# Split edge-pair image transfers, later table loads, and reordered store/reload and squares scheduling in a four-batch spectral block

A Trainium2 kernel in raw Bass, reviewed for correctness before it was run.

## The reference

~~~python
import numpy as np
import jax
import jax.numpy as jnp
def _softmax(x, axis=-1):
    return jax.nn.softmax(x, axis=axis)
def _gelu(x):
    return jax.nn.gelu(x, approximate=True)
def _silu(x):
    return jax.nn.silu(x)
def _sigmoid(x):
    return jax.nn.sigmoid(x)
def _layernorm(x, axis=-1, eps=1e-5):
    m = jnp.mean(x, axis=axis, keepdims=True)
    v = jnp.var(x, axis=axis, keepdims=True)
    return (x - m) / jnp.sqrt(v + eps)
def _scatter_add(tgt, idx, src, axis=0):
    return tgt.at[idx].add(src)
def _segment_sum(src, seg, n):
    return jax.ops.segment_sum(src, seg, n)
kernel_name = 'mk_conv_preact_d1_conv_nhwc256_173335'
def setup_inputs(seed: int = 0):
    np.random.seed(seed)
    _w = jnp.asarray
    def _rec_inputs():
        import jax
        import jax.numpy as jnp
        _gk = jax.random.key(seed)
        x = -0.0003929 + 0.9999 * jax.random.normal(jax.random.fold_in(_gk, 1), (4, 64, 256, 256), jnp.float32)
        return x
    x = _rec_inputs()
    def _L0_conv_setup():
        import jax, jax.numpy as jnp
        import numpy as np
        EPS = 1e-05
        SCALE = 4
        def _inorm(x, w, b):
            mu = x.mean(axis=(-2, -1), keepdims=True)
            var = x.var(axis=(-2, -1), keepdims=True)
            return (x - mu) / jnp.sqrt(var + EPS) * w[None, :, None, None] + b[None, :, None, None]
        def _cplx(w):
            return jax.lax.complex(w[..., 0], w[..., 1])
        def _spec_conv(x, w1, w2, out_hw, bias=None):
            B, Ci, H, W = x.shape
            xf = jnp.fft.rfft2(x, norm='forward')
            m1, m2 = (w1.shape[2], w1.shape[3])
            Ho, Wo = out_hw
            Co = w1.shape[1]
            top = jnp.einsum('bixy,ioxy->boxy', xf[:, :, :m1, :m2], w1)
            bot = jnp.einsum('bixy,ioxy->boxy', xf[:, :, H - m1:, :m2], w2)
            out_ft = jnp.zeros((B, Co, Ho, Wo // 2 + 1), dtype=xf.dtype)
            out_ft = out_ft.at[:, :, :m1, :m2].set(top)
            out_ft = out_ft.at[:, :, Ho - m1:, :m2].set(bot)
            y = jnp.fft.irfft2(out_ft, s=(Ho, Wo), norm='forward')
            if bias is not None:
                y = y + bias[None, :, None, None]
            return y
        def tno_forward(x, kw1, kw2, qw1, qw2, vw1, vw2, mix_w1, mix_w2, mix_bias, mix_skip_w, mix_skip_b, mix_norm_w, mix_norm_b, norm1_w, norm1_b, an_w, an_b, norm2_w, norm2_b, mon_w, mon_b):
            B, C, H, W = x.shape
            xa = x.reshape(B * C, 1, H, W)
            xa_n = _inorm(xa, norm1_w, norm1_b)
            hk, wk = (H // SCALE, W // SCALE)
            k = _spec_conv(xa_n, _cplx(kw1), _cplx(kw2), (hk, wk))
            q = _spec_conv(xa_n, _cplx(qw1), _cplx(qw2), (hk, wk))
            v = _spec_conv(xa_n, _cplx(vw1), _cplx(vw2), (H, W))
            q = q.reshape(B, C, hk * wk)[:, None]
            k = k.reshape(B, C, hk * wk)[:, None]
            v = v.reshape(B, C, H * W)[:, None]
            dprod = jnp.einsum('batd,basd->bats', q, k) * jnp.sqrt(jnp.float32(hk * wk))
            dprod = jax.nn.softmax(dprod, axis=-1)
            att = jnp.einsum('bats,basd->batd', dprod, v)
            att = att.reshape(B * C, 1, H, W)
            att = _inorm(att, an_w, an_b) + xa
            att_n = _inorm(att, norm2_w, norm2_b)
            mix = _spec_conv(att_n, _cplx(mix_w1), _cplx(mix_w2), (H, W), bias=mix_bias)
            skip = jnp.einsum('bihw,oi->bohw', att_n, mix_skip_w) + mix_skip_b[None, :, None, None]
            mixed = _inorm(mix + skip, mix_norm_w, mix_norm_b)
            out = _inorm(mixed, mon_w, mon_b) + att
            return out.reshape(B, C, H, W)
        key = jax.random.key(seed)
        ks = jax.random.split(key, 10)
        B, C, H, W = (4, 64, 256, 256)
        mk, mm = (8, 32)
        s = 0.02
        f32 = jnp.float32
        one = jnp.ones((1,), f32)
        zero = jnp.zeros((1,), f32)
        return {'x': jax.random.normal(ks[0], (B, C, H, W), f32), 'kw1': s * jax.random.normal(ks[1], (1, 1, mk, mk, 2), f32), 'kw2': s * jax.random.normal(ks[2], (1, 1, mk, mk, 2), f32), 'qw1': s * jax.random.normal(ks[3], (1, 1, mk, mk, 2), f32), 'qw2': s * jax.random.normal(ks[4], (1, 1, mk, mk, 2), f32), 'vw1': s * jax.random.normal(ks[5], (1, 1, mk, mk, 2), f32), 'vw2': s * jax.random.normal(ks[6], (1, 1, mk, mk, 2), f32), 'mix_w1': s * jax.random.normal(ks[7], (1, 1, mm, mm, 2), f32), 'mix_w2': s * jax.random.normal(ks[8], (1, 1, mm, mm, 2), f32), 'mix_bias': zero, 'mix_skip_w': jax.random.normal(ks[9], (1, 1), f32), 'mix_skip_b': zero, 'mix_norm_w': one, 'mix_norm_b': zero, 'norm1_w': one, 'norm1_b': zero, 'an_w': one, 'an_b': zero, 'norm2_w': one, 'norm2_b': zero, 'mon_w': one, 'mon_b': zero}
    _L0_conv_all = _L0_conv_setup()
    _L0_conv_in = {k: v for k, v in _L0_conv_all.items() if k in ('kw1', 'kw2', 'qw1', 'qw2', 'vw1', 'vw2', 'mix_w1', 'mix_w2', 'mix_bias', 'mix_skip_w', 'mix_skip_b', 'mix_norm_w', 'mix_norm_b', 'norm1_w', 'norm1_b', 'an_w', 'an_b', 'norm2_w', 'norm2_b', 'mon_w', 'mon_b', )}
    del _L0_conv_all
    return {
        "x": x,
        "L0_conv_kw1": _L0_conv_in["kw1"],
        "L0_conv_kw2": _L0_conv_in["kw2"],
        "L0_conv_qw1": _L0_conv_in["qw1"],
        "L0_conv_qw2": _L0_conv_in["qw2"],
        "L0_conv_vw1": _L0_conv_in["vw1"],
        "L0_conv_vw2": _L0_conv_in["vw2"],
        "L0_conv_mix_w1": _L0_conv_in["mix_w1"],
        "L0_conv_mix_w2": _L0_conv_in["mix_w2"],
        "L0_conv_mix_bias": _L0_conv_in["mix_bias"],
        "L0_conv_mix_skip_w": _L0_conv_in["mix_skip_w"],
        "L0_conv_mix_skip_b": _L0_conv_in["mix_skip_b"],
        "L0_conv_mix_norm_w": _L0_conv_in["mix_norm_w"],
        "L0_conv_mix_norm_b": _L0_conv_in["mix_norm_b"],
        "L0_conv_norm1_w": _L0_conv_in["norm1_w"],
        "L0_conv_norm1_b": _L0_conv_in["norm1_b"],
        "L0_conv_an_w": _L0_conv_in["an_w"],
        "L0_conv_an_b": _L0_conv_in["an_b"],
        "L0_conv_norm2_w": _L0_conv_in["norm2_w"],
        "L0_conv_norm2_b": _L0_conv_in["norm2_b"],
        "L0_conv_mon_w": _L0_conv_in["mon_w"],
        "L0_conv_mon_b": _L0_conv_in["mon_b"],
    }
def reference(x, L0_conv_kw1, L0_conv_kw2, L0_conv_qw1, L0_conv_qw2, L0_conv_vw1, L0_conv_vw2, L0_conv_mix_w1, L0_conv_mix_w2, L0_conv_mix_bias, L0_conv_mix_skip_w, L0_conv_mix_skip_b, L0_conv_mix_norm_w, L0_conv_mix_norm_b, L0_conv_norm1_w, L0_conv_norm1_b, L0_conv_an_w, L0_conv_an_b, L0_conv_norm2_w, L0_conv_norm2_b, L0_conv_mon_w, L0_conv_mon_b):
    import jax
    import jax.numpy as jnp
    def _L0_conv_ref(x, kw1, kw2, qw1, qw2, vw1, vw2, mix_w1, mix_w2, mix_bias, mix_skip_w, mix_skip_b, mix_norm_w, mix_norm_b, norm1_w, norm1_b, an_w, an_b, norm2_w, norm2_b, mon_w, mon_b):
        import jax, jax.numpy as jnp
        import numpy as np
        EPS = 1e-05
        SCALE = 4
        def _inorm(x, w, b):
            mu = x.mean(axis=(-2, -1), keepdims=True)
            var = x.var(axis=(-2, -1), keepdims=True)
            return (x - mu) / jnp.sqrt(var + EPS) * w[None, :, None, None] + b[None, :, None, None]
        def _cplx(w):
            return jax.lax.complex(w[..., 0], w[..., 1])
        def _spec_conv(x, w1, w2, out_hw, bias=None):
            B, Ci, H, W = x.shape
            xf = jnp.fft.rfft2(x, norm='forward')
            m1, m2 = (w1.shape[2], w1.shape[3])
            Ho, Wo = out_hw
            Co = w1.shape[1]
            top = jnp.einsum('bixy,ioxy->boxy', xf[:, :, :m1, :m2], w1)
            bot = jnp.einsum('bixy,ioxy->boxy', xf[:, :, H - m1:, :m2], w2)
            out_ft = jnp.zeros((B, Co, Ho, Wo // 2 + 1), dtype=xf.dtype)
            out_ft = out_ft.at[:, :, :m1, :m2].set(top)
            out_ft = out_ft.at[:, :, Ho - m1:, :m2].set(bot)
            y = jnp.fft.irfft2(out_ft, s=(Ho, Wo), norm='forward')
            if bias is not None:
                y = y + bias[None, :, None, None]
            return y
        def tno_forward(x, kw1, kw2, qw1, qw2, vw1, vw2, mix_w1, mix_w2, mix_bias, mix_skip_w, mix_skip_b, mix_norm_w, mix_norm_b, norm1_w, norm1_b, an_w, an_b, norm2_w, norm2_b, mon_w, mon_b):
            B, C, H, W = x.shape
            xa = x.reshape(B * C, 1, H, W)
            xa_n = _inorm(xa, norm1_w, norm1_b)
            hk, wk = (H // SCALE, W // SCALE)
            k = _spec_conv(xa_n, _cplx(kw1), _cplx(kw2), (hk, wk))
            q = _spec_conv(xa_n, _cplx(qw1), _cplx(qw2), (hk, wk))
            v = _spec_conv(xa_n, _cplx(vw1), _cplx(vw2), (H, W))
            q = q.reshape(B, C, hk * wk)[:, None]
            k = k.reshape(B, C, hk * wk)[:, None]
            v = v.reshape(B, C, H * W)[:, None]
            dprod = jnp.einsum('batd,basd->bats', q, k) * jnp.sqrt(jnp.float32(hk * wk))
            dprod = jax.nn.softmax(dprod, axis=-1)
            att = jnp.einsum('bats,basd->batd', dprod, v)
            att = att.reshape(B * C, 1, H, W)
            att = _inorm(att, an_w, an_b) + xa
            att_n = _inorm(att, norm2_w, norm2_b)
            mix = _spec_conv(att_n, _cplx(mix_w1), _cplx(mix_w2), (H, W), bias=mix_bias)
            skip = jnp.einsum('bihw,oi->bohw', att_n, mix_skip_w) + mix_skip_b[None, :, None, None]
            mixed = _inorm(mix + skip, mix_norm_w, mix_norm_b)
            out = _inorm(mixed, mon_w, mon_b) + att
            return out.reshape(B, C, H, W)
        return tno_forward(x, kw1, kw2, qw1, qw2, vw1, vw2, mix_w1, mix_w2, mix_bias, mix_skip_w, mix_skip_b, mix_norm_w, mix_norm_b, norm1_w, norm1_b, an_w, an_b, norm2_w, norm2_b, mon_w, mon_b)
    def _gn(v, G=32, eps=1e-5):
        B_, H_, W_, C_ = v.shape
        g = v.reshape(B_, H_, W_, G, C_ // G)
        m = jnp.mean(g, axis=(1, 2, 4), keepdims=True)
        s = jnp.var(g, axis=(1, 2, 4), keepdims=True)
        return ((g - m) / jnp.sqrt(s + eps)).reshape(v.shape)
    def _ln_c(v, eps=1e-6):
        m = jnp.mean(v, axis=-1, keepdims=True)
        s = jnp.var(v, axis=-1, keepdims=True)
        return (v - m) / jnp.sqrt(s + eps)
    def _ln_t(v, eps=1e-5):
        m = jnp.mean(v, axis=-1, keepdims=True)
        s = jnp.var(v, axis=-1, keepdims=True)
        return (v - m) / jnp.sqrt(s + eps)
    def _to_tokens(v):
        B_, H_, W_, C_ = v.shape
        return v.reshape(B_, H_ * W_, C_)
    def _from_tokens(t, like):
        return t.reshape(like.shape)
    x = x + _L0_conv_ref(_gn(x), L0_conv_kw1, L0_conv_kw2, L0_conv_qw1, L0_conv_qw2, L0_conv_vw1, L0_conv_vw2, L0_conv_mix_w1, L0_conv_mix_w2, L0_conv_mix_bias, L0_conv_mix_skip_w, L0_conv_mix_skip_b, L0_conv_mix_norm_w, L0_conv_mix_norm_b, L0_conv_norm1_w, L0_conv_norm1_b, L0_conv_an_w, L0_conv_an_b, L0_conv_norm2_w, L0_conv_norm2_b, L0_conv_mon_w, L0_conv_mon_b)
    return x
_drawn_inputs = setup_inputs
def setup_inputs(seed=0):
    import zlib
    import numpy as np
    out = dict(_drawn_inputs(seed))
    spreads = {}
    factors = {'L0_conv_kw1': 8.0, 'L0_conv_kw2': 8.0, 'L0_conv_qw1': 8.0, 'L0_conv_qw2': 8.0}
    for name, (base, spread) in spreads.items():
        noise = np.random.default_rng([zlib.crc32(name.encode()), seed]).standard_normal(out[name].shape)
        drawn = base * np.exp(spread * noise) if base else spread * noise
        out[name] = jnp.asarray(drawn.astype(out[name].dtype))
    for name, factor in factors.items():
        out[name] = (out[name] * factor).astype(out[name].dtype)
    return out
~~~

## The kernel before

This version passed the check below.

Parts that the change does not touch are left out, as marked.

~~~python
import numpy as np
from contextlib import ExitStack
import concourse.bass as bass
from concourse import mybir
B, IMGS, H, W = 4, 64, 256, 256
GROUPS, GW = 32, 8
HC = WC = 2
NU, NV = 64, 32
LU, LV = 17, 8
LOW = LU * LV
U0 = 8
PAIRS, QUADS, NG = IMGS // 2, IMGS // 4, IMGS // 8
TABLES = 15
LAG = 3
RING = 4
QRING = 8
SPLIT = 5
WARM = (2, 4)
PIECES = ((0, 2), (2, 2 * SPLIT), (2 * SPLIT, QUADS))
EPS = 1e-5
LOGIT_SCALE = float(64 * 64) * 64.0
SCALARS = 9
SC_N1W, SC_N1B, SC_AW, SC_N2W, SC_K, SC_MW, SC_OW, SC_AB, SC_OB = range(SCALARS)
U_ORDER = np.concatenate([np.arange(-8, 9), np.arange(9, 32), np.arange(-32, -8)])
def place(image):
    return 4 * (image // 4) + 2 * (image % 2) + image // 2 % 2
def tables():
    p = np.arange(128)
    u = U_ORDER
    ang = lambda a, b: 2 * np.pi * ((np.outer(a, b)) % 256) / 256
    fwd = np.zeros((128, HC, 2, NU))
    for a in range(HC):
        h = 2 * p + a
        fwd[:, a, 0], fwd[:, a, 1] = np.cos(ang(h, u)), np.sin(ang(h, u))
    gw = np.zeros((128, WC, 2, 3, NV))
    for c in range(WC):
        w = c * 128 + p
        co, si = np.cos(ang(w, np.arange(NV))), np.sin(ang(w, np.arange(NV)))
        gw[:, c, 0, 0], gw[:, c, 0, 1], gw[:, c, 0, 2] = co, -si, -co
        gw[:, c, 1, 0], gw[:, c, 1, 1], gw[:, c, 1, 2] = -si, -co, si
    gw /= H * W
    h = np.concatenate([2 * p, 2 * p + 1])
    inv_h = np.tile(np.stack([np.cos(ang(u, h)), -np.sin(ang(u, h))], 1), (2, 1, 1))
    v, w = np.arange(NV), np.arange(W)
    both = np.where(v == 0, 1, 2)[:, None]
    inv_w = np.tile(np.concatenate([both * np.cos(ang(v, w)), -both * np.sin(ang(v, w))]), (2, 1))
    stand = np.arange(IMGS)
    group_of = (p[:, None] // GW == np.arange(16)[None, :])
    side = (stand[:, None] // 2 % 2 == p[None, :] // 64)
    pair = (2 * (stand[:, None] // 4) + stand[:, None] % 2 == np.arange(PAIRS)[None, :])
    rows = np.stack([p % 64 != NV, p % 64 == 0, -1.0 * (p % 64 == NV), p % 64 != U0, p < 64, p >= 64]
                    + [p // 32 == i for i in range(4)], 1)
    f = lambda t: np.ascontiguousarray(t.reshape(t.shape[0], -1).astype(np.float32))
    return {"t_fwd": f(fwd), "t_w": f(gw), "t_inv_h": f(inv_h), "t_inv_w": f(inv_w),
            "t_group": f(group_of), "t_eye": f(np.eye(IMGS)), "t_side": f(side), "t_pair": f(pair),
            "t_rows": f(rows), "t_sel": f(p[:, None] % GROUPS == np.arange(GROUPS)[None, :])}
def spectral_block(nc, x, mix_re, mix_im, mix_mirror, low_w, low_mix, scalars,
                   t_fwd, t_w, t_inv_h, t_inv_w, t_group, t_eye, t_side, t_pair, t_rows, t_sel, out):
    F32 = mybir.dt.float32
    ALU = mybir.AluOpType
    ACT = mybir.ActivationFunctionType
    AX = mybir.AxisListType
    MUL, ADD, SUB = ALU.mult, ALU.add, ALU.subtract
    ctx = ExitStack()
    with ctx:
        def sb(name, shape, dt=F32):
            return ctx.enter_context(nc.sbuf_tensor(name, shape, dt))
        def sem(name):
            return ctx.enter_context(nc.semaphore(name))
        X = sb("X", [128, IMGS, HC, W])
        Y = sb("Y", [128, WC, 2, IMGS, NU])
        SQ = sb("SQ", [128, RING, HC * W])
        T = sb("T", [128, 4, W])
        QP = sb("QP", [128, QRING, GROUPS])
        FWD = sb("FWD", [128, HC, 128])
        GWT = sb("GWT", [128, WC, 2, 3, NV])
        GWR = sb("GWR", [128, WC, 2, 3, NV])
        INVH = sb("INVH", [128, 2, H])
        INVW = sb("INVW", [128, W])
        GROUP = sb("GROUP", [128, 16])
        EYE = sb("EYE", [IMGS, IMGS])
        SIDE = sb("SIDE", [IMGS, 128])
        PAIR = sb("PAIR", [IMGS, PAIRS])
        ROWS = sb("ROWS", [128, 10])
        SEL = sb("SEL", [128, GROUPS])
        ONES = sb("ONES", [128, 128])
        SC = sb("SC", [128, SCALARS])
        KK = sb("KK", [128, 6])
        LW = sb("LW", [IMGS, 3, 2, LOW])
        LM = sb("LM", [IMGS, 2, LOW])
        OLOW = sb("OLOW", [IMGS, LOW])
        MIX = sb("MIX", [128, 2, NV])
        OMEGA = sb("OMEGA", [128, NV])
        FP = sb("FP", [128, 32])
        SCL = sb("SCL", [128, PAIRS])
        BIA = sb("BIA", [128, PAIRS])
        C2 = sb("C2", [128, IMGS])
        ALPHA = sb("ALPHA", [128, 2, 8, GROUPS])
        STA = sb("STA", [IMGS, 64])
        MR = sb("MR", [128, 6, GROUPS])
        MW = sb("MW", [128, 3, WC])
        SUMS = sb("SUMS", [128, 3])
        IM = sb("IM", [IMGS, 36])
        Xf = X[:, :, :, :].rearrange("p i a w -> p i (a w)")
        S = Y[:, 0, 0, :, :].rearrange("p (q t j) n -> p q t j n", t=2, j=2)
        sqf = SQ[0:IMGS, :, :].rearrange("p a n -> p (a n)")
        low3 = lambda ap, r: ap.rearrange("p (r n) -> p r n", r=r)
        QKV = sqf[:, 0:6 * LOW].rearrange("p (n r k) -> p n r k", n=3, r=2)
        TMP = sqf[:, 6 * LOW:10 * LOW].rearrange("p (n r k) -> p n r k", n=2, r=2)
        XL = low3(sqf[:, 10 * LOW:12 * LOW], 2)
        AT = low3(sqf[:, 12 * LOW:15 * LOW], 3)
        tf = T[0:IMGS, :, :].rearrange("p a n -> p (a n)")
        PR = tf[:, 0:2 * IMGS].rearrange("p (n i) -> p n i", n=2)
        XL2 = tf[:, 128:128 + 2 * LOW]
        EARLY = tf[:, 400:528]
        XO = low3(tf[:, 400:400 + 2 * LOW], 2)
        OWN, TOT, PAD = (T[:, 2, :][:, 160 + 32 * 0:224], T[:, 3, 0:64], T[:, 3, 64:128])
        late = Y[0:IMGS, 1, 1, :, :].rearrange("p i u -> p (i u)")
        A, MA, D = (low3(late[:, 64 * i:64 * i + 2 * LOW], 2) for i in (16, 24, 32))
        EI = late[:, 64 * 32 + 2 * LOW:64 * 32 + 2 * LOW + IMGS]
        spare = Y[:, 0, 1, 20:24, :].rearrange("p i u -> p (i u)")
        RC, E2 = spare[0:IMGS, 0:96], spare[0:IMGS, 96:160]
        FPH = spare[:, 160:224]
        af = ALPHA[:, :, :, :].rearrange("p s i g -> p (s i g)")
        pow_of = lambda g: Y[:, 0, 1, 8 * g:8 * g + 4, :]
        weighted_of = lambda g: Y[:, 1, 0, 8 * g:8 * g + 8, :].rearrange("p (t i) u -> p t (i u)", t=2)
        MRE, MIM, MMIR = af[:, 0:NV], af[:, NV:2 * NV], af[:, 2 * NV:2 * NV + 2]
        QT = Y[:, 1, 1, 0:8, :]
        def bank(name):
            return ctx.enter_context(nc.psum_tensor(name, [128, 512], F32))
        psY = [bank(f"psY{i}") for i in range(2)]
        psT = [bank(f"psT{i}") for i in range(2)]
        psP = [bank(f"psP{i}") for i in range(3)]
        psB = bank("psB")
        psM = [psY[0], psY[1], psP[2]]
        psTot, psSta, psZ = psT[0], psB, psP
        psA, psQ = psT[1], psP[0]
        psS = psT[1][:, 480:496]
        load_done = [sem(f"load_done{q}") for q in range(PAIRS)]
        store_done = [sem(f"store_done{q}") for q in range(PAIRS)]
        fwd_in = sem("fwd_in")
        tables_in = sem("tables_in")
        setup_vec = sem("setup_vec")
        setup_pool = sem("setup_pool")
        setup_done = sem("setup_done")
        y_made = sem("y_made")
        y_kept = sem("y_kept")
        squared = sem("squared")
        q_summed = sem("q_summed")
        q_added = sem("q_added")
        link = sem("link")
        sums_made = sem("sums_made")
        totals_in = sem("totals_in")
        pad_made = sem("pad_made")
        totals_made = sem("totals_made")
        gvar_made = sem("gvar_made")
        groot_made = sem("groot_made")
        scaled_w = sem("scaled_w")
        z_made = sem("z_made")
        ivar_made = sem("ivar_made")
        iroot_made = sem("iroot_made")
        qk_ready = sem("qk_ready")
        qk_turned = sem("qk_turned")
        qk_kept = sem("qk_kept")
        logits_made = sem("logits_made")
        max_made = sem("max_made")
        exp_made = sem("exp_made")
        probs_made = sem("probs_made")
        probs_turned = sem("probs_turned")
        probs_kept = sem("probs_kept")
        att_made = sem("att_made")
        att_squared = sem("att_squared")
        att_kept = sem("att_kept")
        modes_made = sem("modes_made")
# ... lines 175 to 182 left out
        root_made = sem("root_made")
        coef_made = sem("coef_made")
        coef_spread = sem("coef_spread")
        scl_kept = sem("scl_kept")
        c2_kept = sem("c2_kept")
        d_made = sem("d_made")
        d_turned = sem("d_turned")
        d_added = sem("d_added")
        s_ready = sem("s_ready")
        alpha_made = sem("alpha_made")
        vector_alpha = sem("vector_alpha")
        x_scaled = sem("x_scaled")
        t_made = sem("t_made")
        t_kept = sem("t_kept")
        synth_made = sem("synth_made")
        out_made = sem("out_made")
        def by_vector(b, i):
            return b == B - 1 and i % 4 == 3 and i >= 16
        def scaled_by_pool(b, n):
            return 64 * b + n - (max(n // 4 - 4, 0) if b == B - 1 else 0)
        def second(b):
            return LAG if b < B - 1 else 1
        def out_bank(b, n):
            return (psP + [psB])[n % 4]
        def second_bank(b):
            return psY[1] if b < B - 1 else psY[0]
        def coef_bank(b, part):
            return second_bank(b) if part else psT[1]
        def low_bank(b, part):
            return second_bank(b) if part else psB
        def factors(n):
            q = n // 4 - 4
            return psY[1][:, GROUPS * q:GROUPS * q + 1] if q < 6 else psY[0][:, GROUPS * (q - 6):GROUPS * (q - 6) + 1]
        def over(ap, dims):
            return bass.AP(ap.tensor, ap.offset, [list(ap.ap[0])] + dims)
        x_v = x.rearrange("b c (p a) w -> b p c (a w)", a=HC)
        out_v = out.rearrange("b c (p a) w -> b p c (a w)", a=HC)
        block = ctx.enter_context(nc.Block())
        @block.sync
        def _(sp):
            def load(nb, q):
                sp.dma_start(Xf[:, 2 * q:2 * (q + 1), :],
                             x_v[nb, :, 2 * q:2 * (q + 1), :]).then_inc(load_done[q], 16)
            def store(b, q):
                sp.wait_ge(out_made, 64 * b + 2 * (q + 1))
                sp.dma_start(out_v[b, :, 2 * q:2 * (q + 1), :],
                             Xf[:, 2 * q:2 * (q + 1), :]).then_inc(store_done[q], 16)
            flat = lambda t: t.rearrange("p r n -> p (r n)")
            small = [(GWT[:, :, :, :, :].rearrange("p a b n v -> p (a b n v)"), t_w), (flat(INVH[:, :, :]), t_inv_h),
                     (INVW[:, :], t_inv_w), (GROUP[:, :], t_group), (EYE[:, :], t_eye), (SEL[:, :], t_sel),
                     (SIDE[:, :], t_side), (PAIR[:, :], t_pair), (ROWS[:, :], t_rows), (SC[:, :], scalars),
                     (MRE, mix_re), (MIM, mix_im), (MMIR, mix_mirror), (flat(LM[:, :, :]), low_mix),
                     (LW[:, :, :, :].rearrange("p n r k -> p (n r k)"), low_w)]
            sp.dma_start(FWD[:, :, :].rearrange("p a n -> p (a n)"), t_fwd).then_inc(fwd_in, 16)
            for q in range(PAIRS):
                load(0, q)
                for dst, src in small[5 * q - 5:5 * q] if q else ():
                    sp.dma_start(dst, src).then_inc(tables_in, 16)
            def batch(b, more):
                for q in range(PAIRS + 1):
                    if q < PAIRS:
                        store(b, q)
                    if more and q:
                        sp.wait_ge(store_done[q - 1], 16 * b + 16)
                        load(b + 1, q - 1)
            for b in range(B):
                batch(b, b < B - 1)
            for q in range(PAIRS):
                sp.wait_ge(store_done[q], 16 * B)
        @block.tensor
        def _(pe):
            mm = nc.tensor.matmul
            def forward(nb, p):
                pe.wait_ge(load_done[p], 16 * nb + 16)
                if not (isinstance(nb, int) and nb == 0 and p < 2):
                    pe.wait_ge(y_kept, 32 * nb + p - 1)
                for i in range(2):
                    for c in range(WC):
                        for a in range(HC):
                            last = mm(psY[p % 2][:, (2 * i + c) * 128:(2 * i + c + 1) * 128],
                                      X[:, 2 * p + i, a, c * 128:(c + 1) * 128], FWD[:, a, :],
                                      start=a == 0, stop=a == HC - 1)
                last.then_inc(y_made, 1)
            def add_squares(nb, k):
                if nb:
                    pe.wait_ge(t_kept, 32 * (nb - 1) + min(2 * (k + LAG + 1) + 2, 32))
                pe.wait_ge(q_summed, 64 * nb + 4 * k + 4)
                quad = QP[:, 4 * (k % 2):4 * (k % 2) + 4, :].rearrange("p i g -> p (i g)")
                mm(psS[:, k:k + 1], quad, ONES[:, 0:1], start=True, stop=True).then_inc(q_added, 1)
            def modes(b, q):
                g = q // 2
                if q % 2 == 0 and g >= 3:
                    pe.wait_ge(mode_weighted, 8 * b + g - 2)
                for jj in range(2):
                    col = 64 * (2 * (q % 2) + jj)
                    both = Y[:, :, :, 4 * q + 2 * jj:4 * q + 2 * jj + 2, :].rearrange("p c k h u -> p c k (h u)")
                    for c in range(WC):
                        for k in range(2):
                            last = mm(over(psM[g % 3][:, col:col + 1], [[256, 2], [1, 64]]), both[:, c, k, :],
                                      over(GWR[:, c, k, 0, 0:1], [[NV, 2], [1, 2 * NV]]),
                                      start=(c, k) == (0, 0), stop=(c, k) == (1, 1))
                if q % 2:
                    last.then_inc(modes_made, 1)
            def inverse_h(b, q):
                for n, (q0, q1) in enumerate(PIECES):
                    if q == q0:
                        pe.wait_ge(s_ready, 3 * b + n + 1)
                if q:
                    pe.wait_ge(t_kept, 32 * b + 2 * q)
                for part in range(2):
                    for h in range(2):
# ... lines 294 to 298 left out
            def inverse_w(b, s):
# ... lines 300 to 302 left out
                if s > 1:
                    pe.wait_ge(out_made, 64 * b + 2 * s - 2)
                for a in range(HC):
                    for i in range(2):
# ... lines 307 to 319 left out
            def turn_low(b, part):
                j0, j1 = (0, 4 * SPLIT) if part == 0 else (4 * SPLIT, 32)
                pe.wait_ge(d_made, 2 * b + part + 1)
                for r in range(2):
# ... lines 324 to 333 left out
            def attend(b):
# ... lines 335 to 343 left out
                for k, n in [(0, n) for n in range(1, 9)] + [(1, n) for n in range(1, 9)] + [(0, 0)]:
                    ps, col = psZ[k if n else 2], 64 * max(n - 1, 0)
                    if n == 0:
                        pe.wait_ge(scaled_w, 4 * b + 4)
# ... lines 348 to 354 left out
                for n in range(8):
                    o, size = (72, 64) if n // 4 else (0, 72)
                    src = QKV[:, (n % 4) // 2, n % 2, o:o + size]
                    last = nc.tensor.transpose(psQ[0:size, 64 * n:64 * (n + 1)], src, EYE[:, :])
                last.then_inc(qk_turned, 1)
                modes(b, 2)
# ... lines 361 to 382 left out
                modes(b, 2 * SPLIT + 5)
            def produce(b, more):
                for u in range(QUADS + (LAG if more else 0)):
                    new = more and u >= LAG
                    if new:
                        if u == LAG:
                            pe.wait_ge(mode_weighted, 8 * b + 8)
                        forward(b + 1, 2 * (u - LAG))
                        if u == LAG + 1:
                            pe.wait_ge(var_made, 2 * b + 2)
                        if u == LAG + 4:
                            pe.wait_ge(c2_kept, 2 * b + 2)
                        if u == LAG + 5:
                            pe.wait_ge(d_added, 6 * b + 6)
                        forward(b + 1, 2 * (u - LAG) + 1)
                    if new and u > LAG:
                        add_squares(b + 1, u - LAG - 1)
                    if u < QUADS:
                        inverse_w(b, 2 * u)
                        if u + 1 < QUADS:
                            inverse_h(b, u + 1)
                        if new and u in (LAG, LAG + 3, LAG + 4):
                            pe.wait_ge(y_kept, 32 * (b + 1) + 2 * (u - LAG) + 2)
                        if u == second(b):
                            energy(b, 1)
                        if u == second(b) + 3:
                            spread(b, 1)
                        if u == second(b) + 4:
                            turn_low(b, 1)
                        inverse_w(b, 2 * u + 1)
                if more:
                    add_squares(b + 1, QUADS - 1)
            pe.wait_ge(setup_vec, 1)
            for n in range(9):
                mm(psZ[0][:, 0:128], ONES[:, :], ONES[:, :], start=True, stop=True)
            pe.wait_ge(fwd_in, 16)
            for k in range(QUADS):
                forward(0, 2 * k)
                forward(0, 2 * k + 1)
                if k == 2:
                    pe.wait_ge(tables_in, 16 * TABLES)
                if k >= 2:
                    add_squares(0, k - 2)
            for k in range(QUADS - 2, QUADS):
                add_squares(0, k)
            pe.wait_ge(setup_done, 1)
            for b in range(B):
                attend(b)
                produce(b, b < B - 1)
        @block.scalar
        def _(act):
            def keep_y(nb, p):
                act.wait_ge(y_made, 32 * nb + p + 1)
                i0 = place(2 * p)
                nc.scalar.activation(Y[:, :, :, i0:i0 + 3:2, :].rearrange("p c k i u -> p i (c k) u"),
                                     psY[p % 2][:, :].rearrange("p (i n u) -> p i n u", i=2, u=NU), ACT.Copy)\
                    .then_inc(y_kept, 1)
            def square(nb, n):
                act.wait_ge(load_done[n // 2], 16 * nb + 16)
                if not (isinstance(nb, int) and nb == 0 and n < RING):
                    act.wait_ge(q_summed, 64 * nb + n - RING + 1)
                nc.scalar.activation(SQ[:, n % RING, :], Xf[:, n, :], ACT.Square).then_inc(squared, 1)
            def mode_powers(b, g):
                act.wait_ge(modes_made, 8 * b + g + 1)
                nc.scalar.activation(pow_of(g), psM[g % 3][:, 0:256].rearrange("p (j n) -> p j n", j=4),
                                     ACT.Square).then_inc(powers, 1)
            def turn(q0, q1, v1):
                nc.scalar.activation(S[:, q0:q1, 1, :, 0:v1], S[:, q0:q1, 0, :, NV:NV + v1], ACT.Copy)
                return nc.scalar.activation(S[:, q0:q1, 1, :, NV:NV + v1], S[:, q0:q1, 0, :, 0:v1], ACT.Copy, scale=-1.0)
            def turn_group(b, g):
                act.wait_ge(products, 8 * b + g + 1)
                turn(2 * g, 2 * g + 2, NV).then_inc(turned, 1)
            def keep_t(b, p):
                if p in (0, 4 * SPLIT):
                    act.wait_ge(scl_kept, 4 * b + (2 if p == 0 else 4))
                act.wait_ge(t_made, 16 * b + p // 2 + 1)
                if p >= 4:
                    act.wait_ge(synth_made, 64 * b + 2 * p - 6)
                nc.scalar.activation(T[:, p % 4, :], psT[p % 2][:, 0:H], ACT.Identity,
                                     bias=BIA[:, p:p + 1], scale=SCL[:, p:p + 1]).then_inc(t_kept, 1)
            def vector_alphas(b, part):
                if part == 0:
                    act.wait_ge(mode_weighted, 8 * b + 8)
                else:
                    act.wait_ge(d_added, 6 * b + 6)
                    act.wait_ge(powers, 8 * b + 8)
                for i in ((19, 23, 27, 31, 35, 39), (43, 47, 51, 55, 59, 63))[part]:
                    last = nc.scalar.activation(over(factors(i), [[1, GROUPS]]), MR[:, 5, :], ACT.Identity,
                                                bias=ONES[:, 0:1], scale=C2[:, place(i):place(i) + 1])
                last.then_inc(vector_alpha, 1)
            def root(b, part):
                act.wait_ge(var_made, 2 * b + part + 1)
                nc.scalar.activation(IM[:, 29:30], IM[:, 28:29], ACT.Sqrt).then_inc(root_made, 1)
            def low_piece(b, n):
                act.wait_ge(d_added, 6 * b + 2 * n + 2)
                turn(*PIECES[n], LV).then_inc(s_ready, 1)
            def attend(b):
                act.wait_ge(gvar_made, b + 1)
                nc.scalar.activation(MR[:, 4, :], MR[:, 3, :], ACT.Sqrt).then_inc(groot_made, 1)
                act.wait_ge(ivar_made, 3 * b + 1)
                nc.scalar.activation(IM[:, 5:6], IM[:, 4:5], ACT.Sqrt).then_inc(iroot_made, 1)
                mode_powers(b, 0)
                act.wait_ge(qk_turned, b + 1)
                for n in range(2):
                    size = (72, 64)[n]
                    nc.scalar.activation(QT[0:size, 4 * n:4 * n + 4, :].rearrange("p n i -> p (n i)"),
                                         psQ[0:size, 256 * n:256 * (n + 1)], ACT.Copy).then_inc(qk_kept, 1)
                act.wait_ge(max_made, b + 1)
                nc.scalar.activation(PR[:, 0, :], psB[0:IMGS, 256:320], ACT.Exp, bias=IM[:, 8:9],
                                     scale=LOGIT_SCALE, accum_out=IM[:, 9:10]).then_inc(exp_made, 1)
                mode_powers(b, 1)
                act.wait_ge(probs_turned, b + 1)
                nc.scalar.activation(PR[:, 1, :], psB[0:IMGS, 320:384], ACT.Copy).then_inc(probs_kept, 1)
                nc.scalar.activation(IM[:, 21:22], IM[:, 20:21], ACT.Sqrt)
                mode_powers(b, 2)
                act.wait_ge(att_made, b + 1)
                nc.scalar.activation(QKV[:, 0, :, :].rearrange("p r n -> p (r n)"), psA[0:IMGS, 0:2 * LOW], ACT.Square,
                                     accum_out=IM[:, 18:19])
# ... lines 501 to 504 left out
                for m in range(2):
                    act.wait_ge(ivar_made, 3 * b + 2 + m)
                    nc.scalar.activation(IM[:, 5 + 17 * m:6 + 17 * m], IM[:, 4:5], ACT.Sqrt).then_inc(iroot_made, 1)
                turn_group(b, 1)
# ... lines 509 to 519 left out
                turn_group(b, SPLIT)
            def produce(b, more):
                for u in range(QUADS + (LAG if more else 0)):
                    new = more and u >= LAG
                    if 0 < u < QUADS:
                        keep_t(b, 2 * u)
                        keep_t(b, 2 * u + 1)
                    if u == 0:
                        mode_powers(b, SPLIT + 2)
                    if not more and u in (2, second(b) + 5):
                        vector_alphas(b, int(u > 2))
                    if u in (second(b), second(b) + 1):
                        turn_group(b, SPLIT + 1 + u - second(b))
                    if u == second(b) + 4:
                        act.wait_ge(d_made, 2 * b + 2)
                    if u == second(b) + 5:
                        low_piece(b, 2)
                    if new:
                        for p in (2 * (u - LAG), 2 * (u - LAG) + 1):
                            square(b + 1, 2 * p)
                            square(b + 1, 2 * p + 1)
                            keep_y(b + 1, p)
                    if u == second(b) + 1:
                        root(b, 1)
            for p in range(PAIRS):
                square(0, 2 * p)
                square(0, 2 * p + 1)
# ... lines 547 to 551 left out
        def _(pool):
            P = nc.gpsimd
# ... lines 554 to 558 left out
            def table(out, a, s1, s2, op0, op1=None):
                return P.tensor_scalar(out, a, s1, s2, op0) if op1 is None else \
                    P.tensor_scalar(out, a, s1, s2, op0, op1)
            def scalar_tables():
# ... lines 563 to 642 left out
            def batch(b):
                for g in range(SPLIT + 1):
                    weigh(b, g)
                    add_products(b, g)
                behind = {2: SPLIT + 1, 8 if b < B - 1 else 3: SPLIT + 2}
                for g in range(NG):
                    if g in (0, SPLIT):
# ... lines 650 to 653 left out
                    for i in range(8 * g, 8 * g + 8):
                        if i == 4 * LAG + 12 and b < B - 1:
                            pool.wait_ge(coef_made, 2 * b + 2)
                        if i in behind:
# ... lines 658 to 661 left out
            pool.wait_ge(setup_vec, 3)
            pool.wait_ge(tables_in, 16 * TABLES)
            scalar_tables()
            mixer_tables()
# ... lines 666 to 669 left out
        def _(dve):
            V = nc.vector
# ... lines 672 to 681 left out
            def tt(out, a, b, op):
                return V.tensor_tensor(out, a, b, op)
            def ts(out, a, s1, s2, op0, op1=None):
                return V.tensor_scalar(out, a, s1, s2, op0) if op1 is None else \
                    V.tensor_scalar(out, a, s1, s2, op0, op1)
            def stt(out, a, s, b, op0, op1):
                return V.scalar_tensor_tensor(out=out, in0=a, scalar=s, in1=b, op0=op0, op1=op1)
            def dot(out, a, b, scale, total):
                return V.tensor_tensor_reduce(out=out, in0=a, in1=b, scale=scale, scalar=0.0, op0=MUL, op1=ADD,
                                              accum_out=total)
            DUMP = TMP[:, 0, :, :]
# ... lines 693 to 702 left out
            setup(V.memset(FP[:, :], 0.0))
            def sum_squares(nb, p):
                k = p // 2
                if p % 2 == 0 and not (isinstance(nb, int) and nb == 0 and k < 2):
                    dve.wait_ge(q_added, 16 * nb + k - 1)
                for n in (2 * p, 2 * p + 1):
                    dve.wait_ge(squared, 64 * nb + n + 1)
                    V.tensor_reduce(QP[:, 4 * (k % 2) + place(n) % 4, :],
                                    SQ[:, n % RING, :].rearrange("p (a g j) -> p g a j", a=HC, j=GW),
# ... lines 712 to 720 left out
            def attend(b):
# ... lines 722 to 753 left out
                ST, Q = STA[:, 0:32], STA[:, 32:64]
# ... lines 755 to 786 left out
                step(V.tensor_copy(AT[:, 1, 8 * LV:8 * LV + 1], sc(SC_N1B)))
                def weights(n0, n1):
                    n, dst, t = n1 - n0, QKV[:, n0:n1, :, :], TMP[:, 0:n1 - n0, :, :]
                    do(tt(dst, over(LW[:, n0, 0, 0:1], [[2 * LOW, n], [0, 2], [1, LOW]]),
                          over(AT[:, 1, 0:1], [[0, n], [LOW, 2], [1, LOW]]), MUL))
                    do(tt(t, over(LW[:, n0, 1, 0:1], [[2 * LOW, n], [0, 2], [1, LOW]]),
                          over(AT[:, 0, 0:1], [[0, n], [LOW, 2], [1, LOW]]), MUL))
                    wait_link()
                    return tt(dst, dst, t, ADD)
                weights(0, 2).then_inc(qk_ready, 1)
                dve.wait_ge(qk_ready, b + 1)
# ... lines 798 to 890 left out
            def keep_spread(b, part):
                p0, p1 = ((0, 4 * SPLIT), (4 * SPLIT, PAIRS))[part]
                ps = coef_bank(b, part)
                dve.wait_ge(coef_spread, 2 * b + part + 1)
                do(ts(BIA[:, p0:p1], ps[:, 352 + p0:352 + p1], ROWS[:, 1:2], None, MUL))
                ts(SCL[:, p0:p1], ps[:, 320 + p0:320 + p1], ROWS[:, 0:1], None, MUL).then_inc(scl_kept, 1)
                wait_link()
                stt(BIA[:, p0:p1], ps[:, 384 + p0:384 + p1], ROWS[:, 2:3], BIA[:, p0:p1], MUL, ADD).then_inc(scl_kept, 1)
                V.tensor_copy(C2[:, 2 * p0:2 * p1], ps[:, 416 + 2 * p0:416 + 2 * p1]).then_inc(c2_kept, 1)
            def add_low(b, n):
                q0, q1 = PIECES[n]
                base = 0 if n < 2 else q0
                dve.wait_ge(d_turned, 2 * b + 1 + (n > 1))
                dve.wait_ge(products, 8 * b + q1 // 2)
                for h in range(2):
                    rows = slice(64 * h, 64 * h + LU)
                    s = S[rows, q0:q1, 0, :, :].rearrange("p q j (r v) -> p q (j r) v", r=2)[:, :, :, 0:LV]
                    d = low_bank(b, n > 1)[rows, 32 * (q0 - base):32 * (q1 - base)].rearrange("p (q n v) -> p q n v", n=4, v=LV)
                    tt(s, s, d, ADD).then_inc(d_added, 1)
            def finish(b, n):
                v = Xf[:, n, :]
                if by_vector(b, n):
                    dve.wait_ge(vector_alpha, 1 + (n >= 40))
                    xs = X[:, n, :, :].rearrange("p a (g j) -> p a g j", j=GW)
                    step(tt(xs, xs, over(factors(n), [[0, HC], [1, GROUPS], [0, GW]]), MUL))
                else:
                    dve.wait_ge(x_scaled, scaled_by_pool(b, n) + 1)
                dve.wait_ge(synth_made, 64 * b + n + 1)
                tt(v, v, out_bank(b, n)[:, :], ADD).then_inc(out_made, 1)
            def produce(b, more):
                for u in range(QUADS + (LAG if more else 0)):
                    if u == 0:
                        weigh_modes(b, SPLIT + 2)
                    if u == (2 if more else 1):
                        fold_powers(b, SPLIT + 2)
                        halve_energies(b, 1)
                    if more and u >= LAG:
                        sum_squares(b + 1, 2 * (u - LAG))
                        sum_squares(b + 1, 2 * (u - LAG) + 1)
                    if u < QUADS:
                        for n in range(4 * u, 4 * u + 4):
                            finish(b, n)
                            if n % 4 == (2 if more else 1):
                                second_part(b, u, more)
            def second_part(b, u, more):
                if u == second(b):
                    deviations(b, 1)
                if u == second(b) + (2 if more else 1):
                    coefficients(b, 1)
                if u == second(b) + 3:
                    keep_spread(b, 1)
                    low_outputs(b)
                if u == second(b) + 4:
                    add_low(b, 2)
            for p in range(PAIRS):
                if p == 5:
                    dve.wait_ge(tables_in, 16 * TABLES)
                sum_squares(0, p)
            dve.wait_ge(setup_done, 1)
            for b in range(B):
                attend(b)
                produce(b, b < B - 1)
def kernel(x, L0_conv_kw1, L0_conv_kw2, L0_conv_qw1, L0_conv_qw2, L0_conv_vw1, L0_conv_vw2, L0_conv_mix_w1,
           L0_conv_mix_w2, L0_conv_mix_bias, L0_conv_mix_skip_w, L0_conv_mix_skip_b, L0_conv_mix_norm_w,
           L0_conv_mix_norm_b, L0_conv_norm1_w, L0_conv_norm1_b, L0_conv_an_w, L0_conv_an_b, L0_conv_norm2_w,
           L0_conv_norm2_b, L0_conv_mon_w, L0_conv_mon_b):
    import concourse.bacc as bacc
    from concourse.bass_utils import run_bass_kernel_spmd
    def low(w1, w2):
        w1, w2 = np.asarray(w1)[0, 0], np.asarray(w2)[0, 0]
        rows = np.concatenate([w2, w1, np.zeros((1,) + w1.shape[1:], w1.dtype)])
        return rows.transpose(2, 0, 1).reshape(-1)
    low_w = np.concatenate([low(L0_conv_qw1, L0_conv_qw2), low(L0_conv_kw1, L0_conv_kw2),
                            low(L0_conv_vw1, L0_conv_vw2)])
    w1, w2 = np.asarray(L0_conv_mix_w1)[0, 0], np.asarray(L0_conv_mix_w2)[0, 0]
    by_u = {u: (w1[u] if u >= 0 else w2[u + 32]) for u in range(-32, 32)}
    mix = np.stack([by_u[u] for u in U_ORDER])
    mirror = np.stack([by_u[-u][0] if u > -32 else np.zeros_like(w1[0, 0]) for u in U_ORDER])
    low_mix = np.stack([by_u[u][:LV] for u in range(-8, 9)]).transpose(2, 0, 1).reshape(-1)
    twice = lambda t: np.ascontiguousarray(np.tile(t, (2, 1)))
    scal = np.concatenate([np.asarray(a).reshape(1) for a in (
        L0_conv_norm1_w, L0_conv_norm1_b, L0_conv_an_w, L0_conv_norm2_w, L0_conv_mix_skip_w,
        L0_conv_mix_norm_w, L0_conv_mon_w, L0_conv_an_b, L0_conv_mon_b)])
    arrays = {
        "in_x": np.ascontiguousarray(x),
        "in_mix_re": twice(mix[:, :, 0]), "in_mix_im": twice(mix[:, :, 1]), "in_mix_mirror": twice(mirror),
        "in_low_w": np.ascontiguousarray(np.broadcast_to(low_w, (IMGS, low_w.size))),
        "in_low_mix": np.ascontiguousarray(np.broadcast_to(low_mix, (IMGS, low_mix.size))),
        "in_scalars": np.ascontiguousarray(np.broadcast_to(scal, (128, SCALARS))),
        **tables(),
    }
    nc = bacc.Bacc("TRN2", target_bir_lowering=False, num_devices=1, dynamic_dma_scratch_size=1024)
    args = [nc.dram_tensor(n, a.shape, mybir.dt.from_np(a.dtype), kind="ExternalInput").ap()
            for n, a in arrays.items()]
    out = nc.dram_tensor("out", (B, IMGS, H, W), mybir.dt.float32, kind="ExternalOutput").ap()
    spectral_block(nc, *args, out)
    r = run_bass_kernel_spmd(nc, [arrays], core_ids=[0])
    return r.results[0]["out"]
~~~

## The change

The change shortens the latency at the batch edges. Pairs 0, 30 and 31 move as single images with their own semaphores, so PE and ACT can start on the first image of a pair and SP can store or reload each half as soon as it is ready. The small tables load after the first image pairs instead of among them, and the waits on them move to the end of the first forward pass. At the end of each batch the last store is issued before the remaining reloads, and one sum of squares yields to the final `finish` calls on the Vector engine.

~~~diff
--- before.py
+++ after.py
@@ -13,8 +13,9 @@
 TABLES = 15
 LAG = 3
 RING = 4
 QRING = 8
+HALVED = (0, PAIRS - 2, PAIRS - 1)
 SPLIT = 5
 WARM = (2, 4)
 PIECES = ((0, 2), (2, 2 * SPLIT), (2 * SPLIT, QUADS))
 EPS = 1e-5
@@ -137,8 +138,10 @@
         psA, psQ = psT[1], psP[0]
         psS = psT[1][:, 480:496]
         load_done = [sem(f"load_done{q}") for q in range(PAIRS)]
         store_done = [sem(f"store_done{q}") for q in range(PAIRS)]
+        load_first = {q: sem(f"load_first{q}") for q in HALVED}
+        store_first = {q: sem(f"store_first{q}") for q in HALVED}
         fwd_in = sem("fwd_in")
         tables_in = sem("tables_in")
         setup_vec = sem("setup_vec")
         setup_pool = sem("setup_pool")
@@ -212,22 +215,43 @@
             return second_bank(b) if part else psB
         def factors(n):
             q = n // 4 - 4
             return psY[1][:, GROUPS * q:GROUPS * q + 1] if q < 6 else psY[0][:, GROUPS * (q - 6):GROUPS * (q - 6) + 1]
+        def loaded(n):
+            return load_first[n // 2] if n % 2 == 0 and n // 2 in HALVED else load_done[n // 2]
         def over(ap, dims):
             return bass.AP(ap.tensor, ap.offset, [list(ap.ap[0])] + dims)
         x_v = x.rearrange("b c (p a) w -> b p c (a w)", a=HC)
         out_v = out.rearrange("b c (p a) w -> b p c (a w)", a=HC)
         block = ctx.enter_context(nc.Block())
         @block.sync
         def _(sp):
+            def load_images(nb, n0, n1, done):
+                sp.dma_start(Xf[:, n0:n1, :], x_v[nb, :, n0:n1, :]).then_inc(done, 16)
+            def store_images(b, n0, n1, done):
+                sp.wait_ge(out_made, 64 * b + n1)
+                sp.dma_start(out_v[b, :, n0:n1, :], Xf[:, n0:n1, :]).then_inc(done, 16)
             def load(nb, q):
-                sp.dma_start(Xf[:, 2 * q:2 * (q + 1), :],
-                             x_v[nb, :, 2 * q:2 * (q + 1), :]).then_inc(load_done[q], 16)
+                if q in HALVED:
+                    load_images(nb, 2 * q, 2 * q + 1, load_first[q])
+                    load_images(nb, 2 * q + 1, 2 * q + 2, load_done[q])
+                else:
+                    load_images(nb, 2 * q, 2 * q + 2, load_done[q])
+            def reload(nb, q):
+                if q in HALVED:
+                    sp.wait_ge(store_first[q], 16 * nb)
+                    load_images(nb, 2 * q, 2 * q + 1, load_first[q])
+                    sp.wait_ge(store_done[q], 16 * nb)
+                    load_images(nb, 2 * q + 1, 2 * q + 2, load_done[q])
+                else:
+                    sp.wait_ge(store_done[q], 16 * nb)
+                    load_images(nb, 2 * q, 2 * q + 2, load_done[q])
             def store(b, q):
-                sp.wait_ge(out_made, 64 * b + 2 * (q + 1))
-                sp.dma_start(out_v[b, :, 2 * q:2 * (q + 1), :],
-                             Xf[:, 2 * q:2 * (q + 1), :]).then_inc(store_done[q], 16)
+                if q in HALVED:
+                    store_images(b, 2 * q, 2 * q + 1, store_first[q])
+                    store_images(b, 2 * q + 1, 2 * q + 2, store_done[q])
+                else:
+                    store_images(b, 2 * q, 2 * q + 2, store_done[q])
             flat = lambda t: t.rearrange("p r n -> p (r n)")
             small = [(GWT[:, :, :, :, :].rearrange("p a b n v -> p (a b n v)"), t_w), (flat(INVH[:, :, :]), t_inv_h),
                      (INVW[:, :], t_inv_w), (GROUP[:, :], t_group), (EYE[:, :], t_eye), (SEL[:, :], t_sel),
                      (SIDE[:, :], t_side), (PAIR[:, :], t_pair), (ROWS[:, :], t_rows), (SC[:, :], scalars),
@@ -235,29 +259,34 @@
                      (LW[:, :, :, :].rearrange("p n r k -> p (n r k)"), low_w)]
             sp.dma_start(FWD[:, :, :].rearrange("p a n -> p (a n)"), t_fwd).then_inc(fwd_in, 16)
             for q in range(PAIRS):
                 load(0, q)
-                for dst, src in small[5 * q - 5:5 * q] if q else ():
+                for dst, src in small[5 * q - 40:5 * q - 35] if q >= 8 else ():
                     sp.dma_start(dst, src).then_inc(tables_in, 16)
             def batch(b, more):
-                for q in range(PAIRS + 1):
-                    if q < PAIRS:
-                        store(b, q)
+                for q in range(PAIRS - 1):
+                    store(b, q)
                     if more and q:
-                        sp.wait_ge(store_done[q - 1], 16 * b + 16)
-                        load(b + 1, q - 1)
+                        reload(b + 1, q - 1)
+                store(b, PAIRS - 1)
+                if more:
+                    for q in range(PAIRS - 2, PAIRS):
+                        reload(b + 1, q - 1)
+                    reload(b + 1, PAIRS - 1)
             for b in range(B):
                 batch(b, b < B - 1)
             for q in range(PAIRS):
                 sp.wait_ge(store_done[q], 16 * B)
+            for q in HALVED:
+                sp.wait_ge(store_first[q], 16 * B)
         @block.tensor
         def _(pe):
             mm = nc.tensor.matmul
             def forward(nb, p):
-                pe.wait_ge(load_done[p], 16 * nb + 16)
                 if not (isinstance(nb, int) and nb == 0 and p < 2):
                     pe.wait_ge(y_kept, 32 * nb + p - 1)
                 for i in range(2):
+                    pe.wait_ge(loaded(2 * p + i), 16 * nb + 16)
                     for c in range(WC):
                         for a in range(HC):
                             last = mm(psY[p % 2][:, (2 * i + c) * 128:(2 * i + c + 1) * 128],
                                       X[:, 2 * p + i, a, c * 128:(c + 1) * 128], FWD[:, a, :],
@@ -412,20 +441,18 @@
                         inverse_w(b, 2 * u + 1)
                 if more:
                     add_squares(b + 1, QUADS - 1)
             pe.wait_ge(setup_vec, 1)
-            for n in range(9):
+            for n in range(6):
                 mm(psZ[0][:, 0:128], ONES[:, :], ONES[:, :], start=True, stop=True)
             pe.wait_ge(fwd_in, 16)
             for k in range(QUADS):
                 forward(0, 2 * k)
                 forward(0, 2 * k + 1)
-                if k == 2:
-                    pe.wait_ge(tables_in, 16 * TABLES)
-                if k >= 2:
-                    add_squares(0, k - 2)
-            for k in range(QUADS - 2, QUADS):
-                add_squares(0, k)
+                if k:
+                    add_squares(0, k - 1)
+            pe.wait_ge(tables_in, 16 * TABLES)
+            add_squares(0, QUADS - 1)
             pe.wait_ge(setup_done, 1)
             for b in range(B):
                 attend(b)
                 produce(b, b < B - 1)
@@ -437,9 +464,9 @@
                 nc.scalar.activation(Y[:, :, :, i0:i0 + 3:2, :].rearrange("p c k i u -> p i (c k) u"),
                                      psY[p % 2][:, :].rearrange("p (i n u) -> p i n u", i=2, u=NU), ACT.Copy)\
                     .then_inc(y_kept, 1)
             def square(nb, n):
-                act.wait_ge(load_done[n // 2], 16 * nb + 16)
+                act.wait_ge(loaded(n), 16 * nb + 16)
                 if not (isinstance(nb, int) and nb == 0 and n < RING):
                     act.wait_ge(q_summed, 64 * nb + n - RING + 1)
                 nc.scalar.activation(SQ[:, n % RING, :], Xf[:, n, :], ACT.Square).then_inc(squared, 1)
             def mode_powers(b, g):
@@ -925,14 +952,17 @@
                         fold_powers(b, SPLIT + 2)
                         halve_energies(b, 1)
                     if more and u >= LAG:
                         sum_squares(b + 1, 2 * (u - LAG))
-                        sum_squares(b + 1, 2 * (u - LAG) + 1)
+                        if u != QUADS - 1:
+                            sum_squares(b + 1, 2 * (u - LAG) + 1)
                     if u < QUADS:
                         for n in range(4 * u, 4 * u + 4):
                             finish(b, n)
                             if n % 4 == (2 if more else 1):
                                 second_part(b, u, more)
+                    if more and u == QUADS - 1:
+                        sum_squares(b + 1, 2 * (u - LAG) + 1)
             def second_part(b, u, more):
                 if u == second(b):
                     deviations(b, 1)
                 if u == second(b) + (2 if more else 1):
@@ -942,11 +972,10 @@
                     low_outputs(b)
                 if u == second(b) + 4:
                     add_low(b, 2)
             for p in range(PAIRS):
-                if p == 5:
-                    dve.wait_ge(tables_in, 16 * TABLES)
                 sum_squares(0, p)
+            dve.wait_ge(tables_in, 16 * TABLES)
             dve.wait_ge(setup_done, 1)
             for b in range(B):
                 attend(b)
                 produce(b, b < B - 1)
~~~

## The check

The check is the build for the chip, then a run in the instruction-level simulator with its race detector on. The run must end, and the outputs must be finite and agree with the reference within bounds. The ways it can end:

A. it passes
B. a data race: two accesses to the same memory (SBUF, PSUM or DRAM) that nothing orders, a PSUM bank conflict among them
C. a semaphore race: a wait that different increments can meet, or an increment or clear that is not ordered with a wait and can change what the wait sees
D. deadlock or hang: instructions wait on each other for ever, whether the build finds the cycle, the simulator stops, or the run times out
E. NaN or inf turns up in an output or on the way
F. wrong values: finite, but they differ from the reference by more than the check allows
G. a read of memory that was never written or still holds another tile's data, or an access out of bounds
H. the build refuses the kernel: no space, an operand or instruction that the hardware rules do not allow, or a check of the builder such as low-precision accumulation
I. the chip stops the program with an error

## The review, before the run

**Least trusted place: the SP `batch` loop.**
- `for q in range(PAIRS - 1)` runs q = 0..30. Its `if more and q: reload(b + 1, q - 1)` therefore reloads pairs 0..29.
- After `store(b, PAIRS - 1)`, `for q in range(PAIRS - 2, PAIRS)` runs q = 30, 31 and calls `reload(b + 1, q - 1)` for pairs 29 and 30.
- `reload(b + 1, PAIRS - 1)` then handles pair 31.
- Pair 29 is reloaded twice in each of the three batch changes. The old loop reloaded every pair once.

**Data effect of the second reload.**
- Pair 29 is not in `HALVED`, so both reloads are one DMA into `Xf[:, 58:60, :]`, each adding 16 to `load_done[29]`.
- The guard before the second is `sp.wait_ge(store_done[q], 16 * nb)`, which is already met. SP never waits for the first reload.
- Between the two, SP waits only on `out_made` up to `64 * b + 64` for the halves of pair 31, about two `finish` calls. Two writes to the same SBUF bytes are then unordered.
- They share the SP queue, but the Trainium skill's "DMA: Bandwidth & Descriptors" says that sharing a queue does not order two DMAs. For these two writes it takes a wait on a completion semaphore.
- The second write is also unordered against PE's `forward(b + 1, 29)` and ACT's `square(b + 1, 58)` and `square(b + 1, 59)`. Those wait for `16 * nb + 16`, which the first reload alone can satisfy.

**Semaphore effect.**
- `load_done[29]` is 16 after batch 0. With nb = 1 the readers wait for 32, while two DMAs take it to 48. Partial increments of both can meet the wait.
- With nb = 2 the wait is 48, already reached before batch 2's data is requested. Images 58 and 59 can be read while still holding batch 1's contents.
- In the first transition both copies carry the same bytes, so values alone would not show the fault there. The race detector should report the overlapping writes at the first batch change.

**Halved pairs.** `load_first` and `store_first` each gain 16 per batch. `loaded(n)` picks `load_first` for images 0, 60 and 62 and `load_done` for 1, 61 and 63. `store_images` waits `64 * b + n1`, matching the in-order `out_made`. `reload` waits for each half's store, and the final waits cover both lists. Safe.

**Tables.** `small[5 * q - 40:5 * q - 35]` for q = 8, 9, 10 gives 0:5, 5:10 and 10:15, which is all 15. SP has no wait before them, so `tables_in` reaches 240. PE and DVE still wait for it before `attend`. `add_squares` uses only `QP` and `ONES`. Safe in the code shown.

**First pass.** `add_squares(0, k - 1)` needs `q_summed` 4k. That needs squares through image 4k−1, which need only `q_summed` 4k−4. DVE's quad k waits `q_added >= k - 1`, which PE supplied in the previous iteration. `QP` alternates two quads. No cycle.

**Moved sum at u = 15.** It delays `sum_squares(b + 1, 25)` past `finish` 60..63. PE at that u needs `add_squares(b + 1, 11)`, meaning `q_summed` 48, supplied at u = 14. ACT's `square(b + 1, 51)` also needs 48. PE's `inverse_w(b, 31)` needs `out_made` 60. The image order of `q_summed` is preserved. No deadlock.

**Remaining points.** Six warm-up matmuls instead of nine change no result. Six extra semaphores leave the visible total below the 256 on the core, of which some are reserved. Shapes and dtypes of the split DMAs match, and no new PSUM region is touched.

**B or C.** Both descriptions apply to pair 29. The second DMA's write conflicts as soon as it goes out, probably before PE or ACT reaches its wait at u = 17. An overlapping-access report is therefore the likelier first failure.

Chances: A 4%, B 62%, C 25%, D 2%, E 1%, F 4%, G 1%, H 1%, I 0%.

Forecast: B.

## The result

The version failed with a data race.

~~~text
RaceCondition: Single-core race (core 0)
WRITE(X) without proper synchronization with prior op WRITE(X) that updates load_done29 to 32, but this WRITE only waited on load_done29 >= 16. Both are SDMA packets (numbered per (queue, engine) ring, over the whole run, in the order their producers registered them): prior is packets on HWDGE queue of SP (qSPDynamicHW) engines 0,1,2,3,4,5,6,7,8,9,10,11,12,13,14,15 (#114 on engine 0); current is packets on HWDGE queue of SP (qSPDynamicHW) engines 0,1,2,3,4,5,6,7,8,9,10,11,12,13,14,15 (#117 on engine 0): same ring (engine 0), but no packet from #114 up to (not including) #117 carries DMB or WB, [cut]
Prior Instruction I-230 :  SP DMACopy wait:S[store_done29]>=16 out=[dt.float32@X_set+29696:[[32768, 128], [512, 2], [1, 512]]] in=[dt.float32@in_x_set+7995392:[[512, 128], [65536, 2], [1, 512]]] queue=qSPDynamicHW mode=Copy oob_is_err=True cce_op=AluOpType.bypass single_packet=False ant_dge_precooked=True  update:S[load_done29]+=16
Current Instruction I-236 :  SP DMACopy wait:S[store_done29]>=16 out=[dt.float32@X_set+29696:[[32768, 128], [512, 2], [1, 512]]] in=[dt.float32@in_x_set+7995392:[[512, 128], [65536, 2], [1, 512]]] queue=qSPDynamicHW mode=Copy oob_is_err=True cce_op=AluOpType.bypass single_packet=False ant_dge_precooked=True  update:S[load_done29]+=16
~~~

## The repair

A later version passed the same check. Against the failing version:

~~~diff
--- before.py
+++ after.py
@@ -257,27 +257,26 @@
                      (SIDE[:, :], t_side), (PAIR[:, :], t_pair), (ROWS[:, :], t_rows), (SC[:, :], scalars),
                      (MRE, mix_re), (MIM, mix_im), (MMIR, mix_mirror), (flat(LM[:, :, :]), low_mix),
                      (LW[:, :, :, :].rearrange("p n r k -> p (n r k)"), low_w)]
             sp.dma_start(FWD[:, :, :].rearrange("p a n -> p (a n)"), t_fwd).then_inc(fwd_in, 16)
             for q in range(PAIRS):
                 load(0, q)
                 for dst, src in small[5 * q - 40:5 * q - 35] if q >= 8 else ():
                     sp.dma_start(dst, src).then_inc(tables_in, 16)
             def batch(b, more):
-                for q in range(PAIRS - 1):
+                for q in range(PAIRS - 2):
                     store(b, q)
                     if more and q:
                         reload(b + 1, q - 1)
-                store(b, PAIRS - 1)
-                if more:
-                    for q in range(PAIRS - 2, PAIRS):
-                        reload(b + 1, q - 1)
-                    reload(b + 1, PAIRS - 1)
+                for q in range(PAIRS - 2, PAIRS):
+                    store(b, q)
+                for q in range(PAIRS - 3, PAIRS) if more else ():
+                    reload(b + 1, q)
             for b in range(B):
                 batch(b, b < B - 1)
             for q in range(PAIRS):
                 sp.wait_ge(store_done[q], 16 * B)
             for q in HALVED:
                 sp.wait_ge(store_first[q], 16 * B)
         @block.tensor
         def _(pe):
             mm = nc.tensor.matmul
~~~

## Which parts matter

Each of these was run through the same check:

- only the part of the repair at lines 266 to 266 (from `for q in range(PAIRS - 1):`) of the failing version: deadlocked ("DeadlockException: Deadlock detected! / simulate(): machine quiescent with 61 timeline(s) still parked — deadlock: /   core 0 I-1935: parked on DeviceAcquire { device: Engine { engine: PE, component: WAIT_STAGE }, role: OTHER, parts: DeviceParts { mask: 65535, mode: 0 } }")
- only the part of the repair at lines 270 to 274 (from `store(b, PAIRS - 1)`) of the failing version: failed with a data race ("RaceCondition: Single-core race (core 0) / WRITE(out) without proper synchronization with prior op WRITE(out) that updates store_first30 to 16, but this WRITE only waited on store_first30 >= 0. Both are SDMA packets (numbered per (queue, engine) ring, over the whole run, in the order their producers registered them): prior is packets on HWDGE queue of SP (qSPDynamicHW) engines 0,1,2,3,4,5,6,7,8,9,10,11,12,13,14,15 (#112 on engine 0); current is packets on HWDGE queue of SP (qSPDynamicHW) engines 0,1,2,3,4,5,6,7,8,9,10,11,12,13,14,15 (#115 on engine 0): s")

## Why

**The fault.** It is in `batch` on SP. `for q in range(PAIRS - 1):` runs q = 0..30, and inside it `reload(b + 1, q - 1)` covers pairs 0..29. After `store(b, PAIRS - 1)`, the tail `for q in range(PAIRS - 2, PAIRS):` runs q = 30 and 31. It calls `reload(b + 1, q - 1)` again, now for pairs 29 and 30. `reload(b + 1, PAIRS - 1)` then adds pair 31. The earlier loop over `range(PAIRS + 1)` reloaded each pair once; this one reloads pair 29 twice.

**How the message arises.** Both instructions write `X_set+29696`, and 29696 = 58 × 512, so they fill images 58 and 59. Both read `in_x_set+7995392`, which is (64 + 58) × 65536, so they read batch 1. This is the change from batch 0 to batch 1.

Pair 29 is not in `HALVED`, so both calls take the branch with `sp.wait_ge(store_done[q], 16 * nb)`, that is 16. The first call already met it, so the second waits for nothing new. The first reload raises `load_done29` from 16 to 32. SP's order at the second reload reaches back only to the batch 0 load, hence "only waited on load_done29 >= 16".

The ring numbers agree. Suppose each DMA puts one packet on engine 0, counted from 0:
- The start takes 51: one `t_fwd`, 35 loads and 15 tables.
- Batch 0 trips q = 0, 1 and 2..29 add 2, 3 and 56, up to #111.
- Trip q = 30 puts the halves of `store(b, 30)` at #112 and #113, and the first reload of pair 29 at #114.
- The halves of pair 31's store are #115 and #116, and the second reload is #117.

**What would have followed.** `load_done[29]` would rise by 32 per batch change: 16, 48, 80, 112. The readers wait for `16 * nb + 16`: 32, 48, 64. From batch 2 on, the wait would already be met before the new data was requested. The run stopped before this, so it is not run.

**The repair.** The main loop becomes `range(PAIRS - 2)`: stores 0..29 and reloads 0..28. The tail stores 30 and 31, then reloads 29, 30 and 31. Every pair is stored once and reloaded once. This cures the fault, because the duplicate write and the extra increments are gone.

The two parts work only together:
- With only line 266 changed, `store(b, 30)` is called nowhere. In SP's code order, `store(b, 31)` and the reload of 29 come first. Then `reload(b + 1, 30)` waits at `sp.wait_ge(store_first[q], 16 * nb)` for 16, and no instruction before or after it can supply that. The run deadlocked. The printed text names a parked PE instruction; the SP wait is read from the code.
- With only the tail changed, the main loop still stores pair 30 and the tail stores it again. The run raced on `WRITE(out)` with `store_first30`, at #112 and #115. That tail still reloads pair 29 twice too, but the doubled store comes first.

A smaller edit should also do: keep the main loop and reload only pairs 30 and 31 after `store(b, PAIRS - 1)` (not run).

**Unrelated lines.** The repair leaves alone the halved transfers, the later table loads, the six warm-up matmuls, the earlier `add_squares` and the moved `sum_squares`. The repaired version passed with all of them.

**Not settled.** No run shows whether a race against the readers of `load_done[29]` would also have been reported, or whether values would have differed.

## On a chip

Possibly, depending on timing: the two overlapping writes at the first batch change carry the same bytes, but by the code's counts PE and ACT could pass their `load_done[29]` waits from batch 2 on before the new images arrive, and so read old contents and give wrong values without an error. The missing order between two DMAs on one queue rests on the Trainium skill's "DMA: Bandwidth & Descriptors"; the early waits rest on the code, and no chip run is shown.

## The review in hindsight

The review was right on both the cause and the letter. The deciding step was writing out both loops' ranges: "`for q in range(PAIRS - 2, PAIRS)` runs q = 30, 31 and calls `reload(b + 1, q - 1)` for pairs 29 and 30", set against reloads 0..29 in the loop before.

It then checked the guard, found `sp.wait_ge(store_done[q], 16 * nb)` already met, and did not take the shared SP queue for an order. The report bears this out: both DMAs show `wait:S[store_done29]>=16`, and the checker finds no ordering on the common ring.

The choice of B over C was argued from time: the second write conflicts when it goes out, "probably before PE or ACT reaches its wait at u = 17". The first report was indeed write against write. Its deadlock checks of the new `add_squares` and `sum_squares` order also fit the outcome, since the repaired version keeps that order and passes.

## What to carry to other kernels

When a software-pipelined loop is shortened and its tail peeled off, list the indices of every load and store on both sides of the cut. Each must occur as often as before the cut, which in this kernel is once per batch: here a repeated reload raced, a half-repair that repeated a store raced, and a half-repair that dropped a store deadlocked. A repeated DMA behind an already satisfied wait is not ordered by sharing a queue, and each extra increment also shifts every later cumulative wait on that semaphore.
